# A change to a kernel

A Trainium2 kernel in raw Bass. Each change is traced through the code before it is run; then its result is given, and at the end why.

## The inputs

From the reference program:

~~~python
kernel_name = 'mk_conv_preact_d2_conv_nchw1024_r4_456f6f'
~~~

The reference program's inputs, by name, type and shape:

~~~text
x: float32 [16, 256, 32, 32]
L0_conv_W1: float32 [8, 16, 256]
L0_conv_b1: float32 [8, 16]
L0_conv_W2: float32 [8, 256, 16]
L0_conv_b2: float32 [8, 256]
L0_conv_Wg: float32 [8, 256]
L0_conv_bg: float32 [8]
L1_conv_in_proj_w: float32 [768, 256]
L1_conv_in_proj_b: float32 [768]
L1_conv_dw_w: float32 [256, 1, 3]
L1_conv_dw_b: float32 [256]
L1_conv_dbc_w: float32 [34, 256]
L1_conv_dbc_b: float32 [34]
L1_conv_A_log: float32 [2, 8]
L1_conv_Dparam: float32 [2]
L1_conv_mobius: float32 [2, 4]
L1_conv_out_proj_w: float32 [256, 256]
L1_conv_out_proj_b: float32 [256]
~~~

## The kernel

This version passes the check below. Parts that the changes do not touch are left out, as marked.

~~~python
import numpy as np
from contextlib import ExitStack
import concourse.bass as bass
from concourse import mybir
F32 = mybir.dt.float32
U32 = mybir.dt.uint32
ALU = mybir.AluOpType
ACT = mybir.ActivationFunctionType
AX = mybir.AxisListType
P = 128
B, C, IMG = 16, 256, 32
N = IMG * IMG
CT = C // P
H, S = 2, 8
E, R = 8, 16
NB = 2
PH = B // NB
NT = N // P
L = 16
CPT = P // L
# ... lines 21 to 23 left out
Q = NB * NT
# ... lines 25 to 35 left out
CONST_W = _at
# ... lines 37 to 50 left out
def build(nc, x_d, w1g_d, b1g_d, w2_d, b2_d, inw_d, inb_d, dww_d, dwb_d, dbcw_d, dbcb_d, alog_d,
          dpar_d, mob_d, outw_d, outb_d, const_d, out_d):
    with ExitStack() as ctx:
        def sb(name, width, dt=F32):
            return ctx.enter_context(nc.sbuf_tensor(name, [P, width], dt))
        def sem(name):
            return ctx.enter_context(nc.semaphore(name))
        def v(tensor, off, *dims, parts=P, p0=0):
            width = tensor.shape[1]
            assert off + sum(st_ * (n_ - 1) for st_, n_ in dims) < width if isinstance(off, int) else True, (tensor.name, off, dims)
            return bass.AP(tensor, p0 * width + off, [[width, parts]] + [list(d) for d in dims])
# ... lines 62 to 64 left out
        cst = sb("cst", CONST_W)
# ... lines 66 to 68 left out
        small = sb("small", 96)
# ... lines 70 to 78 left out
        bblk = sb("bblk", Q * CPT * S)
        cblk = sb("cblk", Q * CPT * S)
        m16 = sb("m16", Q * L)
# ... lines 82 to 84 left out
        bc8 = sb("bc8", 3 * Q * S)
        hs = sb("hs", NB * (NC + 1) * S)
        ch = sb("ch", 4 * 2 * P)
        gt = sb("gt", NB * CT * N)
# ... lines 89 to 91 left out
        idx = sb("idx", H * NT, U32)
        W_OFF = S * EEW
        INB, DWW, DWB, OUTB, DBCB, ANEG, DPAR, MOB = 0, 6, 12, 14, 16, 50, 66, 68
        pj = [ctx.enter_context(nc.psum_tensor(f"pj{i}", [P, HALF], F32)) for i in range(4)]
        tp = [ctx.enter_context(nc.psum_tensor(f"tp{i}", [P, HALF], F32)) for i in range(2)]
        sg = ctx.enter_context(nc.psum_tensor("sg", [P, HALF], F32))
        st = ctx.enter_context(nc.psum_tensor("st", [P, HALF], F32))
# ... lines 99 to 104 stand in the diff
        rows_scattered = sem("rows_scattered")
        x_rows_in = sem("x_rows_in")
# ... lines 107 to 113 left out
        setup_v = sem("setup_v")
        setup_a = sem("setup_a")
# ... lines 116 to 121 stand in the diff
        wr_ready = sem("wr_ready")
        a_full, a_drained = sem("a_full"), sem("a_drained")
        g_full, g_drained = sem("g_full"), sem("g_drained")
        e_full, e_drained = sem("e_full"), sem("e_drained")
        o_full, o_drained = sem("o_full"), sem("o_drained")
# ... lines 127 to 152 left out
        A_U, R_U, G_U, E_U, O_U = NB * 4, H * NB * 2, NB * 4, NB * 4, NB * 4
# ... lines 154 to 160 left out
        def first(i):
            return isinstance(i, int) and i == 0
# ... lines 163 to 170 left out
        def x_view(par, b, ct, off=0, n=N):
# ... lines 172 to 176 left out
        def _(sp):
            def bcast(src, n):
                return bass.AP(src.tensor, 0, [[0, P], [1, n]])
            def load_x(i, par, b):
# ... lines 181 to 188 stand in the diff
            sp.dma_start(v(small, DPAR, (1, 2)), bcast(dpar_d, 2)).then_inc(weights_in, 16)
            sp.dma_start(v(small, DBCB, (1, H * K1)), bcast(dbcb_d, H * K1)).then_inc(weights_in, 16)
            sp.dma_start(v(small, INB, (1, 6)), inb_d).then_inc(weights_in, 16)
            sp.dma_start(v(small, DWW, (1, 6)), dww_d).then_inc(weights_in, 16)
            sp.dma_start(v(small, DWB, (1, 2)), dwb_d).then_inc(weights_in, 16)
            sp.dma_start(v(small, OUTB, (1, 2)), outb_d).then_inc(weights_in, 16)
            for b in range(NB):
                load_x(1, 1, b)
            sp.dma_start(v(inw, 0, (3 * C, CT), (1, 3 * C)), inw_d).then_inc(weights_in, 16)
            sp.dma_start(v(outw, 0, (C, CT), (1, C)), outw_d).then_inc(weights_in, 16)
            sp.dma_start(v(dbcw, 0, (H * K1, CT), (1, H * K1)), dbcw_d).then_inc(weights_in, 16)
            sp.dma_start(v(xp, 0, (136, CT), (1, 136)), w1g_d).then_inc(weights_in, 16)
            sp.dma_start(v(xp, 272, (1, 136), parts=1), b1g_d).then_inc(weights_in, 16)
            sp.dma_start(v(xp, 408, (1, C)), w2_d).then_inc(weights_in, 16)
            sp.dma_start(v(xp, 664, (1, C), parts=E), b2_d).then_inc(weights_in, 16)
            for i in range(2, PH + 2):
                sp.wait_ge(stats_done, i - 1)
                sp.wait_ge(stats_done_a, i - 1)
                for b in range(NB):
                    load_x(i % PH, i % 2, b)
            def load_rows(i):
                sp.wait_ge(rows_scattered, 256 * (i + 1))
                if first(i):
                    sp.wait_ge(params_ready, 1)
                else:
                    sp.wait_ge(ch_used, T_U * i)
                for off, width, loaded in ((NB * P, NB * K1, dbc_rows_in), (0, NB * P, x_rows_in)):
                    sp.dma_start(v(xp, off, (ROW, H * NT), (1, width)),
                                 bass.AP(xt_d, off, [[ROW, P], [P * ROW, H * NT], [1, width]])).then_inc(loaded, 16)
            def store_c(i):
                sp.wait_ge(dbc_rows_in, 16 * (i + 1))
                sp.dma_start(bass.AP(cd_d, 0, [[S * NB, P], [P * S * NB, H * NT], [1, S * NB]]),
                             v(xp, NB * (P + 1 + S), (ROW, H * NT), (1, S * NB))).then_inc(c_stored, 16)
            def load_c(i):
                sp.wait_ge(c_stored, 16 * (i + 1))
                run = L * S * NB
                for h in range(H):
                    for c in range(CPT):
                        sp.dma_start(v(crow, h * NT * run, (run, NT), (1, run), parts=L, p0=c * L),
                                     bass.AP(cd_d, (h * NT * CPT + c) * run, [[0, L], [CPT * run, NT], [1, run]])).then_inc(crow_in[h], 16)
            def store_out(i, par, b):
                sp.wait_ge(out_ready, (i * NB + b + 1) * CT)
                at = i * NB + b
                dst = out_dram[:, at:at + 1] if isinstance(at, int) else out_dram[:, bass.ds(at, 1)]
                sp.dma_start(dst, v(xb[par], b * CT * N, (CT * N, 1), (N, CT), (1, N))).then_inc(out_stored[par][b], 16)
            def cycle(i, par, half, more):
                for h in range(H):
                    sp.wait_ge(r_drained, i * R_U + (h + 1) * 4)
# ... lines 237 to 245 left out
                if more:
                    for b in range(NB):
                        sp.wait_ge(out_stored[par][b], 16 * (half + 1))
# ... lines 249 to 258 left out
            for par in range(2):
                for b in range(NB):
                    sp.wait_ge(out_stored[par][b], 16 * (PH // 2))
        @block.gpsimd
        def _(pool):
            pool.wait_ge(params_ready, 1)
            def hold(semaphore, value):
                if isinstance(value, int) and value <= 0:
                    return
                pool.wait_ge(semaphore, value)
                pool.sem_inc(pool_passed, 1)
# ... lines 270 to 275 left out
            def weights_x(i, par, b):
                if not first(i):
                    hold(g_full, (i - 1) * G_U + (b + 1) * 4)
                scaled(par, b, 0, 0, wa_ready)
            def weights_gate(i, par, b):
                hold(a_full, i * A_U + (b + 1) * 4)
                scaled(par, b, 0, 2 * C, wg_ready)
            def weights_residual(i, par):
                hold(e_full, i * E_U)
                for b in range(NB):
                    scaled(par, b, 1, C, wr_ready)
            def scatter(i, tiles):
                for nt in tiles:
                    hold(stage_ready, i * NT + nt + 1)
                    if nt == 0:
                        hold(dbc_rows_in, 16 * i)
                        hold(x_rows_in, 16 * i)
                    for h in range(H):
                        k = h * NT + nt
                        pool.indirect_dma_start(
                            out=xt_d.ap(), out_offset=bass.IndirectOffsetOnAxis(ap=idx[:, k:k + 1], axis=0),
                            in_=v(stage, (nt * H + h) * ROW, (1, ROW)), in_offset=None).then_inc(rows_scattered, 16)
            def gather(i, h):
                hold(y_stored[h], 16 * (i + 1))
                if h == 0:
                    hold(mblk_ready, H * (i + 1))
                    hold(hs_ready, H * NB * S * (i + 1))
                for nt in range(NT):
                    k = h * NT + nt
                    pool.indirect_dma_start(
                        out=v(big, k * NB * P, (1, NB * P)), out_offset=None, in_=yt_d.ap()[0:(h + 1) * N],
                        in_offset=bass.IndirectOffsetOnAxis(ap=idx[:, k:k + 1], axis=0)).then_inc(y_gathered[h], 16)
            def weigh(i, h):
                hold(ee_ready, i * H + h + 1)
                hold(crow_in[h], 16 * CPT * (i + 1))
                hold(m_step, (i * H + h) * 3)
# ... lines 312 to 318 left out
            def first_tap(i, b):
                for ot in range(CT):
                    hold(a_drained, i * A_U + b * 4 + ot * 2 + 2)
                    hold(x_full, (i * NB + b) * NT)
                    nc.gpsimd.tensor_scalar(v(xf, ot * N, (1, N)), v(xs, ot * (N + 2), (1, N)), v(small, DWW + ot * 3, (1, 1)), 0.0,
                                            ALU.mult, ALU.add).then_inc(conv_step[ot], 1)
            def cycle(i, par, half):
# ... lines 326 to 333 stand in the diff
                if more:
                    weights_gate(i + 1, 1 - par, 0)
                    weights_gate(i + 1, 1 - par, 1)
                    first_tap(i + 1, 1)
                gather(i, 0)
                if more:
                    scatter(i + 1, range(0, 2))
                gather(i, 1)
                if more:
                    scatter(i + 1, range(2, NT))
# ... lines 344 to 360 stand in the diff
            for k in range(4):
                last = nc.scalar.copy(v(crow, k * HALF, (1, HALF)), pj[k][:, :])
            did(last)
            for i in range(PH):
                act.wait_ge(x_in[i % 2][1], 16 * (i // 2 + 1))
                if i:
                    act.wait_ge(stats_done_a, i)
# ... lines 368 to 373 stand in the diff
            did(nc.scalar.activation(v(bc8, 0, (1, E), parts=B), v(bc8, 0, (1, E), parts=B), ACT.Exp,
                                     bias=v(bc8, 140, (1, 1), parts=B), accum_out=v(bc8, 141, (1, 1), parts=B)))
            act.wait_ge(setup_p, P_EXPERT)
            did(nc.scalar.activation(v(dts, 96, (1, 32)), v(tp[1], 0, (1, 32)), ACT.Exp, scale=-1.0))
            act.wait_ge(setup_v, V_VAR2)
            did(nc.scalar.activation(v(dts, 0, (1, 32)), v(dts, 0, (1, 32)), ACT.Sqrt))
            act.wait_ge(params_ready, 1)
            def bias(par, b, ot):
                return v(pcur, (par * NB + b) * PRM_W + PRM_BIAS + ot, (1, 1))
            def project(i, par, b, ot):
                act.wait_ge(pcur_ready, i + 1)
                if b or not first(i):
                    act.wait_ge(conv_step[ot], (i * NB + b) * 3)
                for nt in range(2):
                    k = b * 4 + ot * 2 + nt
                    act.wait_ge(a_full, i * A_U + k + 1)
                    nc.scalar.activation(v(xs, ot * (N + 2) + 1 + nt * HALF, (1, HALF)), pj[k % 4][:, :], ACT.Silu,
                                         bias=bias(par, b, ot)).then_inc(a_drained, 1)
            def convolved(i, b):
                for ot in range(CT):
                    act.wait_ge(conv_step[ot], (i * NB + b + 1) * 3)
                    nc.scalar.activation(v(xf, ot * N, (1, N)), v(xf, ot * N, (1, N)), ACT.Silu,
                                         bias=v(small, DWB + ot, (1, 1))).then_inc(xf_ready, 1)
            def softplus(i):
                act.wait_ge(sp_v, i * 9 + 1)
                nc.scalar.activation(v(dts, 32, (1, 32)), v(dts, 0, (1, 32)), ACT.Exp, scale=-1.0).then_inc(sp_a, 1)
                act.wait_ge(sp_v, i * 9 + 2)
                nc.scalar.activation(v(dts, 96, (1, 32)), v(dts, 64, (1, 32)), ACT.Ln).then_inc(sp_a, 1)
            def decays(i, h):
# ... lines 403 to 408 left out
                for s in range(S):
                    last = nc.scalar.activation(v(big, s * EEW, (1, EEW)), v(sg, 0, (1, EEW)), ACT.Exp,
                                                scale=v(small, ANEG + h * S + s, (1, 1)))
                last.then_inc(ee_ready, 1)
            def rows_out(i, b):
                if b == 0:
                    wait(act, rows_scattered, 256 * i)
                for nt in range(NT):
                    act.wait_ge(x_full, i * X_U + b * NT + nt + 1)
                    o = nt * H * ROW
                    nc.scalar.copy(v(stage, o + b * P, (ROW, H), (1, P)), v(tp[nt % 2], 0, (P, H), (1, P)))
                    nc.scalar.copy(v(stage, o + NB * P + b, (ROW, H), (NB, K1)),
                                   v(tp[nt % 2], 2 * P, (K1, H), (1, K1))).then_inc(x_drained, 1)
# ... lines 422 to 440 left out
            def gate(i, par, units):
                for k in units:
                    b, ct, nt = k // 4, k // 2 % 2, k % 2
                    if k == 0:
                        wait(act, o_full, i * O_U)
                    act.wait_ge(g_full, i * G_U + k + 1)
                    nc.scalar.activation(v(gt, (b * CT + ct) * N + nt * HALF, (1, HALF)), pj[k % 4][:, :], ACT.Silu,
                                         bias=bias(par, b, 4 + ct)).then_inc(g_drained, 1)
            def gate_again(i, b, ct):
                act.wait_ge(g_drained, i * G_U + b * 4 + ct * 2 + 2)
                g = v(gt, (b * CT + ct) * N, (1, N))
                nc.scalar.activation(g, g, ACT.Silu).then_inc(g_ready, 1)
            def residual(i, par):
                for h in range(H):
                    act.wait_ge(y_stored[h], 16 * (i + 1))
                for k in range(E_U):
                    ct, b, nt = k // 4, k // 2 % 2, k % 2
                    act.wait_ge(e_full, i * E_U + k + 1)
                    nc.scalar.activation(v(rs, (b * CT + ct) * N + nt * HALF, (1, HALF)), pj[k % 4][:, :], ACT.Silu,
# ... lines 460 to 467 left out
            def output(i, b):
                act.wait_ge(z_ready, i * 4 + 3 + b)
                for ot in range(CT):
                    for nt in range(2):
                        k = b * 4 + ot * 2 + nt
                        act.wait_ge(o_full, i * O_U + k + 1)
                        nc.scalar.activation(v(rs, (b * CT + ot) * N + nt * HALF, (1, HALF)), pj[k % 4][:, :], ACT.Silu,
                                             bias=v(small, OUTB + ot, (1, 1))).then_inc(o_drained, 1)
# ... lines 476 to 493 stand in the diff
                turned(i, 1, range(0, 4 + AHEAD))
                result(i, 1, 0)
                if more:
                    convolved(i + 1, 1)
                turned(i, 1, range(4 + AHEAD, 8))
                result(i, 1, 1)
                if more:
                    rows_out(i + 1, 1)
                gate_again(i, 1, 1)
                residual(i, par)
                x_again(i, par)
                output(i, 0)
# ... lines 506 to 516 stand in the diff
        def _(dve):
            n = [0]
            def link(ins):
                n[0] += 1
                ins.then_inc(setup_v, 1)
                dve.wait_ge(setup_v, n[0])
            def mark(number):
                assert n[0] == number, n[0]
# ... lines 525 to 531 stand in the diff
            link(nc.vector.tensor_tensor(v(small, m + 8, (1, 2)), v(small, m + 8, (1, 2)), v(small, m + 10, (1, 2)), ALU.subtract))
# ... lines 533 to 544 stand in the diff
            nr, ni, dr, di, t0, t1, den, num = (t8(k) for k in range(8))
            for h in range(H):
                a_, b_, c_, d_ = (v(small, m + 4 * h + k, (1, 1)) for k in range(4))
                nc.vector.tensor_scalar(nr, gx, a_, b_, ALU.mult, ALU.add)
                nc.vector.tensor_scalar(ni, gy, a_, None, ALU.mult)
                nc.vector.tensor_scalar(dr, gx, c_, d_, ALU.mult, ALU.add)
# ... lines 551 to 553 left out
                link(nc.vector.tensor_tensor(den, t0, t1, ALU.add))
                nc.vector.tensor_tensor(t0, nr, dr, ALU.mult)
                link(nc.vector.tensor_tensor(t1, ni, di, ALU.mult))
                link(nc.vector.tensor_tensor(num, t0, t1, ALU.add))
# ... lines 558 to 560 left out
                link(nc.vector.scalar_tensor_tensor(num, t0, 1.3, num, ALU.mult, ALU.add))
                link(nc.vector.reciprocal(den, den))
                link(nc.vector.tensor_tensor(num, num, den, ALU.mult))
                link(nc.vector.tensor_scalar(num, num, 3.4e38, -3.4e38, ALU.min, ALU.max))
# ... lines 565 to 577 stand in the diff
                    return v(m16, (h * NT + nt) * 4 + k, (1, 1))
                lo, hi = nt * P, nt * P + P
                if nt:
                    nc.vector.tensor_scalar(v(mblk, 0, (1, lo)), span(0, lo), mine, None, ALU.is_le, ALU.add, accum_out=count(0))
                if nt < NT - 1:
                    nc.vector.tensor_scalar(v(mblk, N - P, (1, N - hi)), span(hi, N), mine, None, ALU.is_lt, ALU.add, accum_out=count(1))
                nc.vector.scalar_tensor_tensor(v(mblk, 2 * (N - P), (1, P)), span(lo, hi), mine, const("before"), ALU.is_le, ALU.mult, accum_out=count(2))
                link(nc.vector.scalar_tensor_tensor(v(mblk, 2 * N - P, (1, P)), span(lo, hi), mine, const("notbefore"), ALU.is_lt, ALU.mult, accum_out=count(3)))
            link(nc.vector.memset(v(rs, 0, (1, CT * B * 12)), 0.0))
            for i in range(PH):
                for b in range(NB):
                    dve.wait_ge(x_in[i % 2][b], 16 * (i // 2 + 1))
                    for ct in range(CT - b):
                        for half in range(2):
# ... lines 592 to 603 stand in the diff
            link(nc.vector.tensor_reduce(col(MEAN), v(rs, 1, (12, U), (3, 4)), AX.X, ALU.add))
            link(nc.vector.tensor_scalar(col(MEAN), col(MEAN), 0.25, None, ALU.mult))
            link(nc.vector.tensor_tensor(v(rs, 1200, (4, U), (1, 4)), v(rs, 1, (12, U), (3, 4)), v(rs, 1, (12, U), (3, 4)), ALU.mult))
            link(nc.vector.tensor_reduce(col(SQ), v(rs, 1200, (4, U), (1, 4)), AX.X, ALU.add))
# ... lines 608 to 613 stand in the diff
            mark(V_STATS)
            def group_rstd(sqrt_number):
# ... lines 616 to 618 left out
                link(nc.vector.tensor_scalar(v(dts, 0, (1, U)), v(dts, 0, (1, U)), 0.0, EPS, ALU.max, ALU.add))
# ... lines 620 to 622 left out
            mark(V_VAR1)
            dve.wait_ge(setup_a, 4)
# ... lines 625 to 627 left out
            mark(V_Y)
            dve.wait_ge(setup_p, 2)
            link(nc.vector.tensor_copy(v(bc8, 0, (1, 136), parts=B), v(tp[1], 0, (1, 136), parts=B)))
            link(nc.vector.reduce_max(v(bc8, 140, (1, 1), parts=B), v(bc8, 0, (1, E), parts=B), AX.X))
            link(nc.vector.tensor_scalar(v(bc8, 140, (1, 1), parts=B), v(bc8, 140, (1, 1), parts=B), -1.0, None, ALU.mult))
            mark(V_MAX)
            dve.wait_ge(setup_a, 5)
            link(nc.vector.reciprocal(v(bc8, 142, (1, 1), parts=B), v(bc8, 141, (1, 1), parts=B)))
            link(nc.vector.tensor_scalar(v(bc8, 0, (1, E), parts=B), v(bc8, 0, (1, E), parts=B), v(bc8, 142, (1, 1), parts=B), None, ALU.mult))
            link(nc.vector.scalar_tensor_tensor(v(bc8, 8, (R, E), (1, R), parts=B), v(bc8, 8, (R, E), (1, R), parts=B), 0.0,
                                                v(bc8, 0, (1, E), (0, R), parts=B), ALU.max, ALU.mult))
            mark(V_HID)
            dve.wait_ge(setup_p, 3)
            nc.vector.tensor_copy(v(bc8, 160, (1, B)), v(tp[0], 0, (1, B)))
            link(nc.vector.tensor_copy(v(bc8, 180, (1, B), parts=E), v(tp[0], P, (1, B), parts=E)))
            mark(V_HIDT)
            dve.wait_ge(setup_a, 6)
            SC, A_, B_ = v(dts, 96, (1, U)), v(dts, 160, (1, U)), v(dts, 192, (1, U))
            link(nc.vector.tensor_scalar(SC, SC, 1.0, None, ALU.add))
            link(nc.vector.reciprocal(SC, SC))
            link(nc.vector.tensor_tensor(SC, SC, RSTD, ALU.mult))
            link(nc.vector.tensor_scalar(A_, SC, 1.0, None, ALU.add))
# ... lines 650 to 656 left out
            link(nc.vector.tensor_tensor(col(MEAN), col(MEAN), B_, ALU.add))
            link(nc.vector.tensor_tensor(col(T), col(MEAN), col(MEAN), ALU.mult))
            link(nc.vector.tensor_tensor(col(SQ), col(SQ), col(T), ALU.add))
            mark(V_STATS2)
            dve.wait_ge(setup_p, 5)
            group_rstd(6)
            mark(V_VAR2)
            dve.wait_ge(setup_a, 7)
# ... lines 665 to 667 left out
            mark(V_Q)
            per_image = lambda off: v(prm, off, (1, CT), (PRM_W, B))
            nc.vector.tensor_tensor(per_image(PRM_P), v(dts, 128, (B, CT), (1, B)), v(dts, 160, (B, CT), (1, B)), ALU.mult)
            nc.vector.tensor_copy(per_image(PRM_A), v(dts, 160, (B, CT), (1, B)))
            nc.vector.tensor_copy(per_image(PRM_B), v(dts, 192, (B, CT), (1, B)))
# ... lines 673 to 679 stand in the diff
                    dve.wait_ge(e_drained, (i - 1) * E_U)
                src = (v(prm, i * NB * PRM_W, (1, NB * PRM_W)) if isinstance(i, int)
                       else prm[:, bass.ds(i * (NB * PRM_W), NB * PRM_W)])
                nc.vector.tensor_copy(v(pcur, par * NB * PRM_W, (1, NB * PRM_W)), src).then_inc(pcur_ready, 1)
            def convolve(i, b):
                for ot in range(CT):
                    step = (i * NB + b) * 3
                    dst = v(xf, ot * N, (1, N))
                    tap = lambda k: v(xs, ot * (N + 2) + k, (1, N))
                    wt = lambda k: v(small, DWW + ot * 3 + k, (1, 1))
                    if b == 0:
                        dve.wait_ge(a_drained, i * A_U + ot * 2 + 2)
                        wait(dve, x_full, i * X_U)
                        nc.vector.tensor_scalar(dst, tap(0), wt(0), None, ALU.mult).then_inc(conv_step[ot], 1)
                    for k in (1, 2):
                        dve.wait_ge(conv_step[ot], step + k)
                        nc.vector.scalar_tensor_tensor(dst, tap(k), wt(k), dst, ALU.mult, ALU.add).then_inc(conv_step[ot], 1)
            def add_bias(i):
                for nt in range(NT):
                    dve.wait_ge(x_drained, i * X_U + NT + nt + 1)
                    d = v(stage, nt * H * ROW + NB * P, (ROW, H), (NB, K1), (1, NB))
                    nc.vector.tensor_tensor(d, d, v(small, DBCB, (K1, H), (1, K1), (0, NB)), ALU.add).then_inc(stage_ready, 1)
# ... lines 702 to 706 left out
            def softplus(i):
# ... lines 708 to 716 left out
                nc.vector.tensor_scalar(d(WO), d(UO), 1.0, None, ALU.add).then_inc(sp_v, 1)
# ... lines 718 to 721 left out
                nc.vector.tensor_tensor(d(LO), d(LO), d(MO), ALU.add).then_inc(sp_v, 1)
                nc.vector.scalar_tensor_tensor(d(WO), d(WO), -1.0, d(MO), ALU.add, ALU.add).then_inc(sp_v, 1)
# ... lines 724 to 740 left out
            def scans(i, h, b):
# ... lines 742 to 744 left out
                for s in range(S):
                    nc.vector.tensor_tensor_scan(
                        v(hs, (b * (NC + 1) + 1) * S + s, (S, NC)), v(big, s * EEW + TOT + b * NC, (1, NC)),
                        v(st, s, (S, NC)), 0.0, ALU.mult, ALU.add).then_inc(hs_ready, 1)
            def factors(i, h):
# ... lines 750 to 759 left out
                for b in range(NB):
                    last = nc.vector.tensor_tensor(
                        v(bc8, CS + b * NT * S, (S, NT), (1, S)), v(xp, part(h, NB * (1 + S) + b), (ROW, NT), (NB, S)),
# ... lines 763 to 766 left out
                nc.vector.tensor_tensor(v(bblk, 0, (CPT * S, Q), (S, CPT), (1, S)), v(bc8, DBE, (S, Q), (0, CPT), (1, S)),
                                        const("chunk", (0, Q), (1, CPT), (0, S)), ALU.mult).then_inc(bblk_ready, 1)
            def turned_factors(i, h):
# ... lines 770 to 772 left out
                nc.vector.tensor_tensor(v(cblk, 0, (CPT * S, Q), (S, CPT), (1, S)), v(bc8, CS, (S, Q), (0, CPT), (1, S)),
                                        const("chunk", (0, Q), (1, CPT), (0, S)), ALU.mult).then_inc(cblk_ready, 1)
            def token_weights(i, h):
# ... lines 776 to 778 left out
                nc.vector.tensor_tensor(W, W, v(bc8, DB, (1, S), (S, Q), (0, L)), ALU.mult).then_inc(m_step, 1)
                dve.wait_ge(m_step, ih * 3 + 1)
                nc.vector.tensor_reduce(m16[:, :], v(big, W_OFF, (1, Q * L), (Q * L, S)), AX.X, ALU.add).then_inc(m_step, 1)
                dve.wait_ge(m_step, ih * 3 + 2)
                nc.vector.scalar_tensor_tensor(v(m16, 0, (L, Q), (1, L)), const("diag", (0, Q), (1, L)),
                                               v(small, DPAR + h, (1, 1)), v(m16, 0, (L, Q), (1, L)),
                                               ALU.mult, ALU.add).then_inc(m_step, 1)
                dve.wait_ge(m_step, ih * 3 + 3)
                wait(dve, ch_used, ih * 8)
                nc.vector.tensor_tensor(v(mblk, 0, (P, Q), (L, CPT), (1, L)), v(m16, 0, (L, Q), (0, CPT), (1, L)),
                                        const("causal", (0, Q), (L, CPT), (1, L)), ALU.mult).then_inc(mblk_ready, 1)
            def gated(i, h, b):
                dve.wait_ge(g_ready, (i * NB + b) * CT + h + 1)
                for nq in range(2):
                    k = (h * NB + b) * 2 + nq
                    dve.wait_ge(y_full, i * Y_U + k + 1)
                    half_gate = v(gt, (b * CT + h) * N + nq * HALF, (1, HALF))
                    nc.vector.tensor_tensor(half_gate, v(tp[k % 2], 0, (1, HALF)), half_gate, ALU.mult).then_inc(y_drained, 1)
            def add_residual(i, h, b):
# ... lines 798 to 800 left out
                nc.vector.tensor_tensor(v(gt, o, (1, N)), v(gt, o, (1, N)), v(rs, o, (1, N)), ALU.add).then_inc(z_ready, 1)
            def output(i, par, b):
                dve.wait_ge(x1_ready, i * NB + b + 1)
                for ot in range(CT):
                    dve.wait_ge(o_drained, i * O_U + b * 4 + ot * 2 + 2)
                    nc.vector.tensor_tensor(x_view(par, b, ot), x_view(par, b, ot), v(rs, (b * CT + ot) * N, (1, N)),
# ... lines 807 to 813 stand in the diff
                scans(i, 0, 0)
# ... lines 815 to 821 stand in the diff
                token_weights(i, 1)
                scans(i, 1, 1)
                if more:
                    convolve(i + 1, 1)
# ... lines 826 to 833 left out
                output(i, par, 0)
                if more:
# ... lines 836 to 855 stand in the diff
            for ct in range(CT):
                nc.tensor.matmul(v(tp[1], 0, (1, 136), parts=B), v(rs, T + ct * B, (1, B)), v(xp, ct * 136, (1, 136)), start=(ct == 0), stop=False)
            nc.tensor.matmul(v(tp[1], 0, (1, 136), parts=B), const("ones", (1, B), parts=1), v(xp, 272, (1, 136), parts=1),
                             start=False, stop=True).then_inc(setup_p, 1)
            pe.wait_ge(setup_v, V_HID)
            ident16 = const("ident", (1, B), parts=B)
            nc.tensor.transpose(v(tp[0], 0, (1, B)), v(bc8, 8, (1, P), parts=B), ident16)
            nc.tensor.transpose(v(tp[0], P, (1, B), parts=E), v(bc8, 0, (1, E), parts=B), ident16).then_inc(setup_p, 1)
            pe.wait_ge(setup_v, V_HIDT)
            for ct in range(CT):
                o = v(tp[1], ct * B, (1, B))
                nc.tensor.matmul(o, v(xp, 408 + ct * P, (1, P)), v(bc8, 160, (1, B)), start=True, stop=False)
                last = nc.tensor.matmul(o, v(xp, 664 + ct * P, (1, P), parts=E), v(bc8, 180, (1, B), parts=E), start=False, stop=True)
            last.then_inc(setup_p, 1)
            pe.wait_ge(setup_v, V_STATS2)
            nc.tensor.matmul(v(tp[0], 0, (1, 2 * U)), const("group"), v(rs, MEAN, (1, 2 * U)), start=True, stop=True).then_inc(setup_p, 1)
            pe.wait_ge(setup_v, V_Q)
# ... lines 873 to 877 left out
            pe.wait_ge(params_ready, 1)
# ... lines 879 to 892 left out
            def part(o, par, b, slot, ot, nt):
                for ct in range(CT):
                    last = nc.tensor.matmul(o[:, :], v(wsc, (b * CT + ct) * 2 * C + slot * C + ot * P, (1, P)),
                                            x_view(par, b, ct, nt * HALF, HALF), start=(ct == 0), stop=(ct == CT - 1))
                return last
            def project(i, par, half, b, before, units=range(4)):
                for k in units:
                    if k == 0:
                        pe.wait_ge(x_in[par][b], 16 * (PH // 2 + half + 1))
                        pe.wait_ge(wa_ready, i * NB + b + 1)
                    o = pj_slot(k, a_drained, i * A_U + b * 4, before)
                    part(o, par, b, 0, k // 2, k % 2).then_inc(a_full, 1)
            def rows(i, b, before, tiles=range(NT)):
                pe.wait_ge(xf_ready, (i * NB + b + 1) * CT)
                for nt in tiles:
                    o = tp_slot(nt, x_drained, i * X_U + b * NT, before)
# ... lines 909 to 915 left out
            def segments(i, h):
                wait(pe, ee_ready, i * H + h)
                nc.tensor.matmul(v(sg, SEG, (1, Q * L)), const("after"), v(rseg, h * Q * L, (1, Q * L)), start=True, stop=True)
                nc.tensor.matmul(v(sg, CUM, (1, Q)), const("upto"), v(dts, 192 + h * Q, (1, Q)), start=True, stop=True)
                nc.tensor.matmul(v(sg, TOT, (1, Q * CPT)), const("ones"), v(rtot, h * Q * CPT, (1, Q * CPT)),
                                 start=True, stop=True).then_inc(sg_full, 1)
            def x_rows(h, b, g):
                return v(xp, (h * NT + g) * ROW + b * P, (1, P))
            def chunk_sums(i, h, b):
                wait(pe, hs_ready, ((i * H + h) * NB + b) * S)
                if h == 0 and b == 0:
                    pe.wait_ge(x_rows_in, 16 * (i + 1))
                pe.wait_ge(bblk_ready, i * H + h + 1)
                for g in range(NT):
                    last = nc.tensor.matmul(v(st, g * CPT * S, (1, CPT * S)), x_rows(h, b, g),
                                            v(bblk, (b * NT + g) * CPT * S, (1, CPT * S)), start=True, stop=True)
                last.then_inc(st_full, 1)
# ... lines 933 to 964 left out
            def gate(i, par, units, before):
                for k in units:
                    b = k // 4
                    if k % 4 == 0:
                        pe.wait_ge(wg_ready, i * NB + b + 1)
                    o = pj_slot(k, g_drained, i * G_U, before)
                    part(o, par, b, 0, k // 2 % 2, k % 2).then_inc(g_full, 1)
# ... lines 972 to 984 left out
            def output(i, before):
                for k in range(O_U):
                    b, ot, nt = k // 4, k // 2 % 2, k % 2
                    if k % 4 == 0:
                        pe.wait_ge(z_ready, i * 4 + 3 + b)
                    o = pj_slot(k, o_drained, i * O_U, before)
                    for h in range(CT):
                        last = nc.tensor.matmul(o[:, :], v(outw, h * C + ot * P, (1, P)),
                                                v(gt, (b * CT + h) * N + nt * HALF, (1, HALF)), start=(h == 0), stop=(h == CT - 1))
                    last.then_inc(o_full, 1)
# ... lines 995 to 1014 stand in the diff
                r_half = (r_drained, i * R_U + 4)
                t_half = (t_drained, i * T_U + 8)
                r_all = (r_drained, (i + 1) * R_U)
                t_all = (t_drained, (i + 1) * T_U)
                if more:
                    project(*nxt, 1, r_half, range(0, 2))
                chunk_sums(i, 1, 1)
                if more:
                    for k in range(2):
                        rows(i + 1, 0, t_half, range(4 * k, 4 * k + 4))
                        project(*nxt, 1, r_half, range(2 + k, 3 + k))
                results(i, 1, (x_drained, (i + 1) * X_U + NT) if more else t_half,
                        (a_drained, (i + 2) * A_U) if more else r_half)
                for k in range(4):
                    if more:
                        rows(i + 1, 1, t_all, range(2 * k, 2 * k + 2))
                    residual(i, par, range(k, k + 1), r_all)
                turn_back(i, 0, (x_drained, (i + 2) * X_U) if more else t_all)
                residual(i, par, range(4, 6), None)
                turn_back(i, 1, None, (0,))
                residual(i, par, range(6, 8), None)
# ... lines 1036 to 1056 stand in the diff
    from concourse.bass_utils import run_bass_kernel_spmd as _run
    w = {k: np.ascontiguousarray(np.asarray(a)) for k, a in inputs.items()}
    L1, L0 = "L1_conv_", "L0_conv_"
# ... lines 1060 to 1093 left out
~~~

## The check

Each version is built for the chip and then run in the instruction-level simulator with its race detector on. The run must end, and the outputs must be finite and agree with the reference within bounds. A version can fail by a data race, a semaphore race, a deadlock, NaN or inf, wrong values, a read of memory that it has not written, or a refusal by the build. The simulator fills memory that was never written with NaN and refuses most reads of bytes that still belong to an earlier tile.

## Change 1, to the kernel above

~~~diff
--- before.py
+++ after.py
@@ -99,6 +99,7 @@
         def const(name, *dims, off=0, parts=P):
             width = CONST_WIDTHS[name]
             return v(cst, CONST_AT[name] + off, *(dims or ((1, width),)), parts=parts)
+        grid_in = sem("grid_in")
         weights_in = sem("weights_in")
         x_in = [[sem(f"x_in{par}{b}") for b in range(NB)] for par in range(2)]
         out_stored = [[sem(f"out_stored{par}{b}") for b in range(NB)] for par in range(2)]
@@ -116,6 +117,7 @@
         setup_p = sem("setup_p")
         setup_g = sem("setup_g")
         params_ready = sem("params_ready")
+        ranks_ready = sem("ranks_ready")
         pcur_ready = sem("pcur_ready")
         wa_ready = sem("wa_ready")
         wg_ready = sem("wg_ready")
@@ -181,8 +183,8 @@
                 at = i * NB + b
                 src = x_dram[:, at:at + 1] if isinstance(at, int) else x_dram[:, bass.ds(at, 1)]
                 sp.dma_start(v(xb[par], b * CT * N, (CT * N, 1), (N, CT), (1, N)), src).then_inc(x_in[par][b], 16)
-            sp.dma_start(cst[:, :], const_d).then_inc(weights_in, 16)
-            sp.dma_start(v(small, MOB, (1, 8)), bcast(mob_d, 8)).then_inc(weights_in, 16)
+            sp.dma_start(cst[:, :], const_d).then_inc(grid_in, 16)
+            sp.dma_start(v(small, MOB, (1, 8)), bcast(mob_d, 8)).then_inc(grid_in, 16)
             for b in range(NB):
                 load_x(0, 0, b)
             sp.dma_start(v(small, ANEG, (1, 16)), bcast(alog_d, 16)).then_inc(weights_in, 16)
@@ -326,8 +328,9 @@
                 more = not last_phase(i)
                 weigh(i, 0)
                 if more:
-                    hold(pcur_ready, i + 2)
-                    weights_x(i + 1, 1 - par, 0)
+                    if not first(i):
+                        hold(pcur_ready, i + 2)
+                        weights_x(i + 1, 1 - par, 0)
                     weights_x(i + 1, 1 - par, 1)
                 weights_residual(i, par)
                 weigh(i, 1)
@@ -344,17 +347,19 @@
             hold(pcur_ready, 1)
             for b in range(NB):
                 weights_x(0, 0, b)
-            first_tap(0, 1)
             for b in range(NB):
                 weights_gate(0, 0, b)
-            scatter(0, range(NT))
+            first_tap(0, 1)
+            hold(ranks_ready, 1)
+            scatter(0, range(0, 4))
+            hold(pcur_ready, 2)
+            weights_x(1, 1, 0)
+            scatter(0, range(4, NT))
             phases(pool, cycle)
         @block.scalar
         def _(act):
             def did(ins):
                 ins.then_inc(setup_a, 1)
-            act.wait_ge(weights_in, 16 * 16)
-            did(nc.scalar.activation(v(small, ANEG, (1, 16)), v(small, ANEG, (1, 16)), ACT.Exp))
             act.wait_ge(setup_v, V_MOB)
             did(nc.scalar.activation(v(small, MOB + 10, (1, 2)), v(small, MOB + 8, (1, 2)), ACT.Sqrt))
             act.wait_ge(setup_g, 1)
@@ -368,6 +373,8 @@
                 src = x_view(i % 2, 1, 1)
                 nc.scalar.activation(v(gt, 0, (1, N)), src, ACT.Identity, accum_out=v(rs, 400 + i, (1, 1)))
                 nc.scalar.activation(v(gt, N, (1, N)), src, ACT.Square, accum_out=v(rs, 408 + i, (1, 1))).then_inc(stats_done_a, 1)
+            act.wait_ge(weights_in, 14 * 16)
+            did(nc.scalar.activation(v(small, ANEG, (1, 16)), v(small, ANEG, (1, 16)), ACT.Exp))
             act.wait_ge(setup_v, V_VAR1)
             did(nc.scalar.activation(v(dts, 0, (1, 32)), v(dts, 0, (1, 32)), ACT.Sqrt))
             act.wait_ge(setup_v, V_MAX)
@@ -476,18 +483,21 @@
             def cycle(i, par, half):
                 more = not last_phase(i)
                 decays(i, 0)
-                for k in range(3):
-                    gate(i, par, range(2 * k, 2 * k + 2))
-                    gate_again(i, k // 2, k % 2)
+                if not first(i):
+                    for k in range(3):
+                        gate(i, par, range(2 * k, 2 * k + 2))
+                        gate_again(i, k // 2, k % 2)
                 decays(i, 1)
-                gate(i, par, range(6, 8))
+                if not first(i):
+                    gate(i, par, range(6, 8))
                 turned(i, 0, range(0, AHEAD))
-                if more:
+                if more and not first(i):
                     for ot in range(CT):
                         project(i + 1, 1 - par, 0, ot)
                 results(i, 0, AHEAD)
-                if more:
+                if more and not first(i):
                     convolved(i + 1, 0)
+                if more:
                     rows_out(i + 1, 0)
                     for ot in range(CT):
                         project(i + 1, 1 - par, 1, ot)
@@ -506,11 +516,21 @@
                 if more:
                     softplus(i + 1)
                 output(i, 1)
-            for b in range(NB):
-                for ot in range(CT):
-                    project(0, 0, b, ot)
-                convolved(0, b)
-                rows_out(0, b)
+            for ot in range(CT):
+                project(0, 0, 0, ot)
+            convolved(0, 0)
+            rows_out(0, 0)
+            for ot in range(CT):
+                project(0, 0, 1, ot)
+            gate(0, 0, range(0, 4))
+            convolved(0, 1)
+            rows_out(0, 1)
+            gate(0, 0, range(4, 8))
+            for k in range(3):
+                gate_again(0, k // 2, k % 2)
+            for ot in range(CT):
+                project(1, 1, 0, ot)
+            convolved(1, 0)
             softplus(0)
             phases(act, cycle)
         @block.vector
@@ -525,7 +545,7 @@
             nc.vector.memset(v(xs, 0, (N + 2, CT), (1, 1)), 0.0)
             nc.vector.memset(v(xs, N + 1, (N + 2, CT), (1, 1)), 0.0)
             link(nc.vector.memset(v(hs, 0, ((NC + 1) * S, NB), (1, S)), 0.0))
-            dve.wait_ge(weights_in, 16 * 16)
+            dve.wait_ge(grid_in, 2 * 16)
             m = MOB
             link(nc.vector.tensor_tensor(v(small, m + 8, (1, 2)), v(small, m, (4, 2)), v(small, m + 3, (4, 2)), ALU.mult))
             link(nc.vector.tensor_tensor(v(small, m + 10, (1, 2)), v(small, m + 1, (4, 2)), v(small, m + 2, (4, 2)), ALU.mult))
@@ -533,12 +553,11 @@
             link(nc.vector.scalar_tensor_tensor(v(small, m + 8, (1, 2)), v(small, m + 8, (1, 2)), -1.0, v(small, m + 8, (1, 2)), ALU.mult, ALU.max))
             link(nc.vector.tensor_scalar(v(small, m + 8, (1, 2)), v(small, m + 8, (1, 2)), 1e-3, None, ALU.max))
             mark(V_MOB)
-            dve.wait_ge(setup_a, 2)
+            dve.wait_ge(setup_a, 1)
             link(nc.vector.reciprocal(v(small, m + 12, (1, 2)), v(small, m + 10, (1, 2))))
             for h in range(H):
                 link(nc.vector.tensor_scalar(v(small, m + 4 * h, (1, 4)), v(small, m + 4 * h, (1, 4)), v(small, m + 12 + h, (1, 1)), None, ALU.mult))
             link(nc.vector.tensor_scalar(v(small, m + 3, (4, 2)), v(small, m + 3, (4, 2)), 1e-6, None, ALU.add))
-            link(nc.vector.tensor_scalar(v(small, ANEG, (1, 16)), v(small, ANEG, (1, 16)), -1.0, None, ALU.mult))
             def t8(k):
                 return v(bc8, k * NT, (1, NT))
             gx, gy = const("gridcol", (1, NT)), const("gridcol", (1, NT), off=NT)
@@ -565,13 +584,14 @@
                 link(nc.vector.tensor_tensor(v(big, h * N, (P, NT), (1, P)), v(bc8, 7 * NT, (1, NT), (0, P)),
                                              const("ident", (0, NT), (1, P)), ALU.mult))
             mark(V_DIAG)
-            dve.wait_ge(setup_a, 3)
+            dve.wait_ge(setup_a, 2)
+            MINE = 4 * H * NT
             for k in range(H * NT):
                 nc.vector.scalar_tensor_tensor(v(mblk, k * P, (1, P)), v(crow, k * P, (1, P)), 1.0, const("ident"),
-                                               ALU.mult, ALU.mult, accum_out=v(bc8, 80 + k, (1, 1)))
+                                               ALU.mult, ALU.mult, accum_out=v(m16, MINE + k, (1, 1)))
             link(nc.vector.memset(v(m16, 0, (1, 4 * H * NT)), 0.0))
             def rank(h, nt):
-                mine = v(bc8, 80 + h * NT + nt, (1, 1))
+                mine = v(m16, MINE + h * NT + nt, (1, 1))
                 def span(lo, hi):
                     return v(crow, h * N + lo, (1, hi - lo))
                 def count(k):
@@ -592,12 +612,8 @@
                             unit = ct * B + i * NB + b
                             last = nc.vector.bn_stats(v(rs, unit * 12 + half * 6, (1, 6)), x_view(i % 2, b, ct, half * HALF, HALF))
                 last.then_inc(stats_done, 1)
-                for k in (2 * i, 2 * i + 1):
-                    rank(k // NT, k % NT)
+                rank(0, i)
             dve.wait_ge(stats_done, PH)
-            link(nc.vector.tensor_reduce(v(bblk, 0, (1, H * NT)), v(m16, 0, (4, H * NT), (1, 4)), AX.X, ALU.add))
-            nc.vector.tensor_scalar(v(idx, 0, (1, NT)), v(bblk, 0, (1, NT)), 0.0, None, ALU.add)
-            link(nc.vector.tensor_scalar(v(idx, NT, (1, NT)), v(bblk, NT, (1, NT)), float(N), None, ALU.add))
             U = CT * B
             MEAN, SQ, T = 1024, 1024 + U, 1024 + 2 * U
             col = lambda off: v(rs, off, (1, U))
@@ -608,6 +624,8 @@
             link(nc.vector.tensor_reduce(col(T), v(rs, 2, (12, U), (3, 4)), AX.X, ALU.add))
             link(nc.vector.tensor_scalar(col(T), col(T), 1.0 / N, None, ALU.mult))
             link(nc.vector.scalar_tensor_tensor(col(SQ), col(SQ), 0.25, col(T), ALU.mult, ALU.add))
+            dve.wait_ge(setup_a, 3)
+            link(nc.vector.tensor_scalar(v(small, ANEG, (1, 16)), v(small, ANEG, (1, 16)), -1.0, None, ALU.mult))
             dve.wait_ge(stats_done_a, PH)
             nc.vector.tensor_scalar(v(rs, MEAN + B + 1, (NB, PH)), v(rs, 400, (1, PH)), 1.0 / N, None, ALU.mult)
             link(nc.vector.tensor_scalar(v(rs, SQ + B + 1, (NB, PH)), v(rs, 408, (1, PH)), 1.0 / N, None, ALU.mult))
@@ -673,7 +691,7 @@
             dve.wait_ge(setup_p, 6)
             link(nc.vector.tensor_tensor(v(prm, PRM_BIAS, (1, 6), (PRM_W, B)), v(tp[1], 0, (B, 6), (1, B)),
                                          v(small, INB, (1, 6), (0, B)), ALU.add))
-            nc.vector.memset(v(m16, 0, (1, 1)), 0.0).then_inc(params_ready, 1)
+            nc.vector.memset(v(gt, 0, (1, 1)), 0.0).then_inc(params_ready, 1)
             def take_params(i, par):
                 if not (isinstance(i, int) and i < 2):
                     dve.wait_ge(x1_ready, (i - 1) * NB)
@@ -807,7 +825,7 @@
                                             ALU.add).then_inc(out_ready, 1)
             def cycle(i, par, half):
                 more = not last_phase(i)
-                if more:
+                if more and not first(i):
                     take_params(i + 1, 1 - par)
                 factors(i, 0)
                 turned_factors(i, 0)
@@ -815,7 +833,7 @@
                 scans(i, 0, 1)
                 token_weights(i, 0)
                 factors(i, 1)
-                if more:
+                if more and not first(i):
                     convolve(i + 1, 0)
                 turned_factors(i, 1)
                 scans(i, 1, 0)
@@ -836,20 +854,27 @@
                     softplus(i + 1)
                 output(i, par, 1)
             take_params(0, 0)
-            for b in range(NB):
-                convolve(0, b)
+            convolve(0, 0)
+            for nt in range(NT):
+                rank(1, nt)
+            link(nc.vector.tensor_reduce(v(bblk, 0, (1, H * NT)), v(m16, 0, (4, H * NT), (1, 4)), AX.X, ALU.add))
+            nc.vector.tensor_scalar(v(idx, 0, (1, NT)), v(bblk, 0, (1, NT)), 0.0, None, ALU.add)
+            nc.vector.tensor_scalar(v(idx, NT, (1, NT)), v(bblk, NT, (1, NT)), float(N), None, ALU.add).then_inc(ranks_ready, 1)
+            convolve(0, 1)
             add_bias(0)
+            take_params(1, 1)
+            convolve(1, 0)
             softplus(0)
             phases(dve, cycle)
         @block.tensor
         def _(pe):
             U = CT * B
             MEAN, T = 1024, 1024 + 2 * U
-            pe.wait_ge(weights_in, 16 * 16)
             pe.wait_ge(setup_v, V_DIAG)
             for k in range(4):
                 last = nc.tensor.matmul(pj[k][:, :], const("ones"), v(big, k * HALF, (1, HALF)), start=True, stop=True)
             last.then_inc(setup_g, 1)
+            pe.wait_ge(weights_in, 14 * 16)
             pe.wait_ge(setup_v, V_STATS)
             nc.tensor.matmul(v(tp[0], 0, (1, 2 * U)), const("group"), v(rs, MEAN, (1, 2 * U)), start=True, stop=True).then_inc(setup_p, 1)
             pe.wait_ge(setup_v, V_Y)
@@ -995,20 +1020,25 @@
             def cycle(i, par, half):
                 more = not last_phase(i)
                 nxt = (i + 1, 1 - par, half + par)
-                before_g = (a_drained, A_U) if first(i) else (o_drained, i * O_U)
+                before_g = (o_drained, i * O_U)
                 before_t = (x_drained, X_U) if first(i) else (y_drained, i * Y_U)
                 g_all = (g_drained, (i + 1) * G_U)
                 pe.wait_ge(r_ready, i * 2 + 2)
                 segments(i, 0)
-                gate(i, par, range(0, 4), before_g)
-                chunk_sums(i, 0, 0)
-                segments(i, 1)
-                gate(i, par, range(4, 5), before_g)
-                chunk_sums(i, 0, 1)
-                gate(i, par, range(5, 8), before_g)
+                if first(i):
+                    chunk_sums(i, 0, 0)
+                    segments(i, 1)
+                    chunk_sums(i, 0, 1)
+                else:
+                    gate(i, par, range(0, 4), before_g)
+                    chunk_sums(i, 0, 0)
+                    segments(i, 1)
+                    gate(i, par, range(4, 5), before_g)
+                    chunk_sums(i, 0, 1)
+                    gate(i, par, range(5, 8), before_g)
                 for k in range(AHEAD):
                     turn(i, 0, k, before_t)
-                if more:
+                if more and not first(i):
                     project(*nxt, 0, g_all)
                 results(i, 0, before_t, (a_drained, (i + 1) * A_U + 4) if more else g_all, AHEAD,
                         between=lambda: chunk_sums(i, 1, 0))
@@ -1036,21 +1066,24 @@
                 turn_back(i, 1, None, (1,))
                 output(i, (e_drained, (i + 1) * E_U))
             project(0, 0, 0, 0, None)
+            project(0, 0, 0, 1, (a_drained, 4))
             rows(0, 0, None)
-            project(0, 0, 0, 1, (a_drained, 4))
+            gate(0, 0, range(0, 4), (a_drained, A_U))
             rows(0, 1, (x_drained, NT))
+            gate(0, 0, range(4, 8), None)
+            project(1, 1, 0, 0, (g_drained, G_U))
             phases(pe, cycle)
 V_MOB = 6
-V_STATS = 63
-V_VAR1 = 67
-V_Y = 70
-V_MAX = 73
-V_HID = 76
-V_HIDT = 77
-V_STATS2 = 91
-V_VAR2 = 95
-V_DIAG = 35
-V_Q = 98
+V_STATS = 53
+V_VAR1 = 57
+V_Y = 60
+V_MAX = 63
+V_HID = 66
+V_HIDT = 67
+V_STATS2 = 81
+V_VAR2 = 85
+V_DIAG = 34
+V_Q = 88
 P_EXPERT = 4
 def kernel(**inputs):
     import concourse.bacc as _bacc
~~~

### Trace

1. The hunks, in order.
- New semaphores `grid_in` and `ranks_ready`.
- SP: the `cst` and `MOB` loads move from `weights_in` to `grid_in`.
- Pool cycle: phase 0 no longer runs `weights_x(1, 1, 0)`.
- Pool prelude: `weights_gate` precedes `first_tap`; `ranks_ready` is held; `weights_x(1,1,0)` sits between two halves of scatter 0.
- ACT setup: the `ANEG` Exp moves behind the statistics loop, on `weights_in` 14*16.
- ACT cycle and prelude: phase 0's gates, three `gate_again`, `project(1,1,0,·)` and `convolved(1,0)` move to the prelude.
- DVE setup: waits on `grid_in` and renumbered `setup_a`; `mine` moves from `bc8` to `m16`; only `rank(0, i)` stays in the loop; the `idx` lines leave; the `ANEG` negate moves; the final memset targets `gt`.
- DVE cycle and prelude: `take_params(1,1)`, `convolve(1,0)` and `rank(1, nt)` go to the prelude.
- PE: the weight wait moves; phase 0's gates and first projection move to the prelude; V constants change.

2. DMA counts. The old 16 are `cst`, MOB, ANEG, DPAR, DBCB, INB, DWW, DWB, OUTB, inw, outw, dbcw, w1g, b1g, w2, b2. Two leave, so 14*16 is the full count and 32 is the full count of `grid_in`. The Trainium skill's DMA page says only the full increment means data landed; both waits ask for the full sum. No printed wait still asks for 16*16.

3. Does an engine now read a weight too early? DVE before V_DIAG uses `MOB` and constants only, behind `grid_in`. PE's first matmul reads "ones" behind `setup_v, V_DIAG`, which follows DVE's `grid_in` wait. ACT's first work follows V_MOB. DVE reads `INB` behind `setup_p, 6`, after PE's `weights_in` wait. Pool starts at `params_ready`, later still. `ANEG` is read by ACT after its own 14*16 wait. All reads are covered.

4. `setup_a` numbers: MOB Sqrt 1, crow copies 2, ANEG Exp 3, then VAR1's Sqrt 4 as before. DVE waits 1, 2, 3, 4. Can DVE's wait on 3 block ACT? ACT reaches the Exp after eight statistics trips; these need `x_in` and its own `stats_done_a`. SP's reloads need `stats_done`, which DVE gives inside its loop, before the wait. All weight DMAs are issued before SP's loop. No cycle.

5. `mark` assertions. V_DIAG drops one link (the negate): 34. Then memset m16 35, memset rs 36, eight ranks 44, four mean/square links 48, two T links and the SQ link 51, negate 52, final statistics link 53. `V_STATS = 53` agrees. Each later constant drops by 10 and no link between them changes. The later rank links use the running `n[0]` and have no mark.

6. Does rank data survive until the prelude? `m16` is Q*L = 256 wide; counts occupy 0..63 and `MINE` is 64, so 64..79 holds `mine`, outside the memset. The printed setup writes nothing else in `m16`, the closing memset having moved to `gt`; `token_weights` comes in cycle 0, behind the ranks on DVE. `bc8`, overwritten by the expert gate, no longer holds `mine`. `crow` is next written by `load_c(0)`, behind `c_stored`, `dbc_rows_in`, `rows_scattered` and hence `ranks_ready`. `mblk` is scratch until `token_weights`.

7. `idx` on Pool. `link` follows the reduction into `bblk`; the second `idx` write increments `ranks_ready`. The first carries no semaphore, but the Trainium skill describes VectorE's queue as strict FIFO, and the next op starts after the pipe drains, so the second's completion is behind the first's. Pool holds `ranks_ready` before any scatter. `hold` adds to `pool_passed`; no printed line waits on that.

8. The `gt` memset: could it clobber ACT's work? ACT's statistics scratch in `gt` is finished by `stats_done_a, PH`, waited earlier on DVE. ACT's gates come after `params_ready`, which this memset raises. Both sides are ordered.

9. PE prelude and `pj` slots. The lines of `pj_slot` are left out; the use of `(a_drained, 4)` for the second projection means the previous user's total. `project(0,b0)` fills a_full 1..4; b1 follows drains 1..4; gate 0..3 names total 8, the drains of b1; gate 4..7 with None has its own `g_drained` to go by, as k is at least 4; `project(1,1,0,0)` names 8 gates. Cycle 0's `results` then names `(a_drained, 12)`: 8 plus the four units of phase 1, b0. That matches. Its x wait is 16*(4+0+1) = 80, and par 1 gets loads 1, 3, 5, 7, 9, five of 16.

10. Walk the prelude for a deadlock. Pool gives wa_ready 1, 2; a_full 4 and 8 let both `weights_gate` run. ACT drains b0; DVE runs `convolve(0,0)`; ACT gives xf_ready 2; PE rows(0,0), after project b1, gives x_full 8; ACT drains rows, then a_drained 5..8. PE gate 0..3 has wg_ready 1 and ACT drains it. Pool's `first_tap(0,1)` has a_drained 6/8 and x_full 8; DVE, after the ranks, reaches conv_step 6. ACT convolves, PE rows(0,1), ACT copies them out, DVE adds the bias.
PE gate 4..7 has wg_ready 2. Pool scatters four tiles, sees pcur_ready 2 (DVE takes parameters after all `add_bias`, which needs no scatter), and writes wa_ready 3. PE projects, ACT waits pcur_ready 2, conv_step 6 and a_full 9..12, then DVE's `convolve(1,0)` brings conv_step to 9. Both then reach `softplus(0)`. Closed without a cycle.

11. Early reuse of buffers. `wsc` b0: gate weights go in after a_full 4; phase 1's go in after `g_full` 4, the four b0 gates. b1's in cycle 0 hold g_full 8. `xs`: ACT's phase 1 write waits conv_step 6, all taps of (0,1). `xf`: `convolve(1,0)` waits x_full 16, so rows(0,1) has been read out; `first_tap(0,1)` waits x_full 8. `pcur` par 1 has no earlier reader. `stage` is rewritten in cycle 0 behind rows_scattered 256.

12. Was anything run twice or dropped in phase 0? ACT's gates, PE's gates and `project(1,b0)`, DVE's `take_params(1)` and `convolve(1,0)`, Pool's `weights_x(1,b0)` are each skipped by `first(i)` and done once in the prelude. `rows_out(1,0)` and `project(1,1,1,ot)` remain in cycle 0. g_ready gets 1..3 in the prelude and 4 from the retained `gate_again(i, 1, 1)`, as `gated` counts them. PE rows(1,0) needs xf_ready 6, from prelude `convolved(1,0)`.

13. Weighing. No fault was found; left-out slot helpers are the residual uncertainty. The riskiest new access is `rank(1, nt)` reading `m16` and `crow` long after setup; for `m16` it closes on `mine` lying in 64..79, with `token_weights` behind the ranks on DVE, and for `crow` on `hold(ranks_ready, 1)`, which stands ahead of the chain to `load_c`. The forecast is a pass.

Verdict before the run: it passes the check (chance of passing: 88 in 100).

### Result

The version passed the check.

## Why change 1 passed

A near version deadlocked:

~~~text
DeadlockException: Deadlock detected!
simulate(): machine quiescent with 49 timeline(s) still parked — deadlock:
  core 0 I-130: parked on SemWait { wait: SyncWait { sync_type: semaphore, id: 140, ant_name: Some("r_drained"), wait_mode: sem_ge_imm, wait_value: Some(8), wait_reg: None }, receive_overhead_ns: 0 }
  core 0 I-1535: parked on SemWait { wait: SyncWait { sync_type: semaphore, id: 143, ant_name: Some("t_full"), wait_mode: sem_ge_imm, wait_value: Some(9), wait_reg: None }, receive_overhead_ns: 4 }
[cut]
~~~

From that version to this one:

~~~diff
--- before.py
+++ after.py
@@ -498,4 +498,5 @@
                 if more and not first(i):
                     convolved(i + 1, 0)
+                if more:
                     rows_out(i + 1, 0)
                     for ot in range(CT):
~~~

The place most easily broken is ACT's cycle 0. The change skips only the work moved to the prelude: phase 0's gates with three `gate_again` calls, `project(1, 1, 0, ot)` and `convolved(1, 0)`. `rows_out(i + 1, 0)` and the projection of b = 1 must still run there. The line that keeps them is the bare `if more:` between `convolved(i + 1, 0)` and `rows_out(i + 1, 0)`.

The near version lacks that one line, so both calls fall under `if more and not first(i):` and vanish in phase 0, while PE still runs `rows(i + 1, 0, t_half, ...)` and `project(*nxt, 1, r_half, ...)` under `if more`. ACT's copies in `rows_out` raise `x_drained`, and its projections raise `a_drained`. PE's `results(i, 1, ...)` names `(x_drained, (i + 1) * X_U + NT)` and `(a_drained, (i + 2) * A_U)`, 16 for the latter at i = 0, against 12 without the four b = 1 units.

The message shows parked waits on `r_drained` 8 and `t_full` 9. With `R_U` = 8, the first is SP's wait for h = 1 of phase 0. Likely PE stopped in phase 1's rows or projections, so the later turns never filled. The part of the message shown does not name PE's wait. The rule, that each awaited total needs its increments, comes from the code.

The trace in hindsight. The forecast was right. Step 12 decided it: it states that `rows_out(1,0)` and `project(1,1,1,ot)` "remain in cycle 0", which is exactly what the near version loses, though it does not quote the `if more:` that keeps them. Step 9's 8 plus four is 12, as the code has it.

Step 7 is false where it closes on "the next op starts after the pipe drains": the Vector page says the DRAIN is not a data-visibility fence and that an unheld next op starts earlier. The first `idx` write has no increment of its own; the simulator accepts it, which settles nothing about the chip.

Steps 9 and 11 rest partly on left-out lines (`pj_slot`, `scaled`). The pass settles those doubts for the simulator.

To carry over. When a guard such as `not first(i)` is added to move part of a phase into a prelude, check on each engine that the neighbouring calls keep their old guard, and that every total another engine awaits is still reached in phase 0.
